# A change to a kernel

A Trainium2 kernel in raw Bass. Each change is traced through the code before it is run; then its result is given, and at the end why.

## The inputs

From the reference program:

~~~python
kernel_name = 'mk_gps_d1_gnn_r8_0f00c7'
~~~

The reference program's inputs, by name, type and shape:

~~~text
x: float32 [1250, 512]
src: int32 [20000]
dst: int32 [20000]
L0_gnn_W: float32 [512, 512]
L0_gnn_b: float32 [512]
L0_mix_Wq: float32 [512, 512]
L0_mix_bq: float32 [512]
L0_mix_Wk: float32 [512, 512]
L0_mix_bk: float32 [512]
L0_mix_Wv: float32 [512, 512]
L0_mix_bv: float32 [512]
L0_mix_Wo: float32 [512, 512]
L0_mix_bo: float32 [512]
L0_ffn_Wq: float32 [512, 512]
L0_ffn_Wgate: float32 [512, 4]
L0_ffn_Wk: float32 [512, 512]
L0_ffn_Wv: float32 [512, 512]
L0_ffn_Wb: float32 [512, 8]
L0_ffn_Wa: float32 [512, 8]
L0_ffn_A_log: float32 [8]
L0_ffn_dt_bias: float32 [8]
L0_ffn_Wg: float32 [512, 512]
L0_ffn_o_norm_weight: float32 [64]
L0_ffn_Wo: float32 [512, 512]
~~~

## The kernel

This version passes the check below. Parts that the changes do not touch are left out, as marked.

~~~python
import concourse.bass as bass
from concourse import mybir
from contextlib import ExitStack
import numpy as np
N, D, H, DH = 1250, 512, 8, 64
P = 125
NT = N // P
KC = D // 128
NE = 20000
EPP = NE // P
E = 4
SLOTS = 2 * N
NCH = SLOTS // P
HH = H // 2
CW = HH * P
WB = 3
SC = 18
SW = NT * SC
PLACES = SC * 128
UC = 16
MAXR = -(-NE // PLACES)
ROUND_STEPS = 10
FILLS = 8
OW = 126
LEVELS = 6
QSEG = [(0, 418), (418, 416), (834, 416)]
G_FLOOR = -110.0
def consts():
# ... lines 29 to 38 left out
    iota = np.tile(np.arange(N, dtype=np.float16), (128, 1))
    return {"ident": np.eye(128, dtype=np.float32), "tri": np.ascontiguousarray(tri), "iota": iota}
def gps_layer(nc, d, out):
    f32, i32, f16 = mybir.dt.float32, mybir.dt.int32, mybir.dt.float16
    ALU = mybir.AluOpType
    ACT = mybir.ActivationFunctionType
    AX = mybir.AxisListType.X
    ctx = ExitStack()
    with ctx:
        def sb(name, shape, dt=f32):
            return ctx.enter_context(nc.sbuf_tensor(name, shape, dt))
        def sem(name):
            return ctx.enter_context(nc.semaphore(name))
        qkv_slots = nc.dram_tensor("qkv_slots", [SLOTS, 3 * D], f32, kind="Internal").ap()
        gb_slots = nc.dram_tensor("gb_slots", [SLOTS, 2 * H], f32, kind="Internal").ap()
        o_slots = nc.dram_tensor("o_slots", [SLOTS, D], f32, kind="Internal").ap()
        x_all = sb("x_all", [P, NT, D])
        xT = sb("xT", [128, KC, N])
        big = sb("big", [128, NT * N])
        cnt = big[0:P, :].rearrange("p (t n) -> p t n", t=NT)
        qT = big[:, 0:KC * N].rearrange("p (k n) -> p k n", k=KC)
        hs = sb("hs", [P, NT, D])
        W = sb("W", [128, 5, KC, D])
        ident = sb("ident_sb", [128, 128])
        tri = sb("tri_sb", [P, (3 + LEVELS + 1) * P])
        iota = sb("iota_sb", [128, N], f16)
        ones = sb("ones", [128, 128])
        onesq = sb("onesq", [P, P])
        zeros16 = sb("zeros16", [P, 512], f16)
        phalf = sb("phalf", [P, 16 + 64])
        b_k, b_v, b_o = (big[0:P, KC * N + n * D:KC * N + (n + 1) * D] for n in range(3))
        b_g = sb("b_g", [P, D])
        b_q = sb("b_q", [128, KC])
        onorm = sb("onorm", [P, DH])
        alog = sb("alog", [P, H])
        dtb = sb("dtb", [P, H])
        wsm = sb("wsm", [128, KC, E + 2 * H])
        ei = sb("ei", [P, 2, EPP], i32)
        ef = sb("ef", [P, 2, EPP])
        stats = sb("stats", [P, NT, 6])
        mv = sb("mv", [P, NT, 2])
        rstd = sb("rstd", [P, NT])
        xn = sb("xn", [P, 2, D])
        tA = sb("tA", [128, 2, D])
        tB = sb("tB", [128, 2, D])
        tC = sb("tC", [128, 2, D])
        rows_all = sb("rows", [128, 6 * D])
        rows = rows_all[0:P, :].rearrange("p (a n) -> p a n", a=2)
        kvbd = sb("kvbd", [128, KC, 128])
        ksbd = sb("ksbd", [128, KC, 2])
        den = sb("den", [P, 2, H])
        dinv = sb("dinv", [P, NT])
        deg = sb("deg", [P, NT])
        xTf = xT[0:P, :, :].rearrange("p k n -> p (k n)")
        over = xTf[:, 0:11 * EPP].rearrange("p (b j) -> p b j", b=11)
        binm = xTf[:, 11 * EPP:21 * EPP].rearrange("p (b j) -> p b j", b=NT)
        seen = xTf[:, 21 * EPP:31 * EPP].rearrange("p (b j) -> p b j", b=NT)
        tAf = tA[0:P, :, :].rearrange("p a n -> p (a n)")
        e_row, e_col, e_loc, e_dst, e_tile, e_rank = (tAf[:, n * EPP:(n + 1) * EPP] for n in range(6))
        e_all = tAf[:, 0:4 * EPP].rearrange("p (a j) -> p a j", a=4)
        tBf = tB[0:P, :, :].rearrange("p a n -> p (a n)")
        e_int = tBf[:, 0:EPP].bitcast(i32)
        e_q = tBf[:, EPP:2 * EPP]
        e_ok = tBf[:, 600:600 + EPP]
        s_tile = tC[:, 1, 0:4 * SC].rearrange("p (w a j) -> p w a j", w=2, a=2)
        s_cols = tBf[:, 800:800 + 4 * UC].rearrange("p (a j) -> p a j", a=4)
        cnt_pb, off_pb, tot_b = (tBf[:, 400 + 16 * n:400 + 16 * n + NT] for n in range(3))
        over_r = tBf[:, 480:480 + MAXR - 1]
        n_max, n_r = tBf[:, 500:501], tBf[:, 502:503]
        rounds = sb("rounds", [P, 1], i32)
        srt = tC[:, 0, 0:2 * SW].rearrange("p (a n) -> p a n", a=2)
        rowsf = rows_all[:, :].bitcast(f16)
        oh_row = rowsf[0:P, 0:2 * 128].rearrange("p (u n) -> p u n", u=2)
        oh_col = rowsf[0:P, 256:256 + 4 * SW].rearrange("p (u n) -> p u n", u=2)
        Wf = W[:, :, :, :].rearrange("p w k n -> p (w k n)").bitcast(f16)
        oh_src = Wf[:, 0:WB * OW].rearrange("p (u n) -> p u n", u=WB)
        oh_dst = Wf[:, WB * OW:WB * (OW + N)].rearrange("p (u n) -> p u n", u=WB)
        TCOLS = ((0, 500), (500, 500), (1000, 250))
        LE, GT, LT = tri[:, 0:P], tri[:, P:2 * P], tri[:, 2 * P:3 * P]
        def level_mask(lv):
            return tri[:, (3 + lv) * P:(4 + lv) * P]
        mask1T = level_mask(LEVELS)
        lg = sb("lg", [P, NT, E + 2 * H])
        rt = big[0:P, 20 * CW:20 * CW + 10 * NT * H].rearrange("p (a t h) -> p a t h", a=10, t=NT)
        sc = sb("sc", [P, E, NT])
        rk = sb("rk", [P, E, NT])
        sel = sb("sel", [P, E, NT])
        pos = sb("pos", [P, E, NT])
        tots = sb("tots", [P, E * NT])
        offs = sb("offs", [P, E * NT])
        one40 = sb("one40", [P, E * NT])
        fst = sb("fst", [P, E, NT])
        t4 = sb("t4", [P, 4, E, NT])
        c_pos = sb("c_pos", [P, 2, NT])
        c_w = sb("c_w", [P, 2, NT])
        c_m = sb("c_m", [P, 2, NT])
        c_f = sb("c_f", [P, 2, NT])
        c_t = sb("c_t", [P, 2, NT])
        sp_t = sb("sp_t", [P, 4, NT])
        posi = sb("posi", [P, 2, NT], i32)
        gb = sb("gb", [P, NT, 2, 2 * H])
        nrm = sb("nrm", [P, 2, 2 * H])
        gbs = sb("gbs", [P, NCH, 2 * H])
        gs = sb("gs", [P, NCH, H])
        gam = sb("gam", [P, NCH, H])
        bet = sb("bet", [P, NCH, H])
        bdec = sb("bdec", [P, NCH, H])
        gtot = sb("gtot", [128, NCH, HH])
        state = sb("state", [128, HH, 2 * DH])
        ktile, qtile, vtile = rows[:, 0, 0:D], rows[:, 0, D:2 * D], rows[:, 0, 2 * D:3 * D]
        kdec = rows[:, 1, 0:D]
        zt = rows[:, 1, D:2 * D]
        ot = rows[:, 1, 2 * D:3 * D]
        sdec = sb("sdec", [128, HH, 2 * DH])
        def cmat(n, half, parts=P):
            at = (n * 2 + half) * CW
            return big[0:parts, at:at + CW].rearrange("p (h i) -> p h i", h=HH)
        RG, BM, DT, AT, PT, TT = range(6)
        BS, RES, T0 = 9, 10, 11
        UU = T0
        def cmat16(n, half):
            at = (12 + n // 2 * 2 + half) * CW + n % 2 * CW // 2
            return big[0:P, at:at + CW // 2].bitcast(f16).rearrange("p (h i) -> p h i", h=HH)
        T16, TT16, B16, AT16 = range(4)
        ident16 = big[0:P, 24 * CW:24 * CW + 64].bitcast(f16)[:, 0:P]
        kT2 = big[:, 16 * CW:17 * CW].rearrange("p (j n) -> p j n", j=HH)
        qT2 = big[:, 17 * CW:18 * CW].rearrange("p (j n) -> p j n", j=HH)
        bank = ctx.enter_context(nc.psum_tensor("bank", [128, 8, 512], f32))
        S = {n: sem(n) for n in (
            "x_loaded", "consts_loaded", "edges_loaded", "bias_loaded", "small_loaded",
            "eps_added", "rstd_done", "xn_done", "xT_psum", "xT_done",
            "proj_psum", "proj_sum", "proj_neg", "proj_exp", "proj_done", "kv_psum", "kv_done",
            "h_psum", "h_done", "att_psum", "att_done", "attT_psum", "attT_done",
            "mix_psum", "mix_done", "mix_added", "filled", "onehots_done", "cells_done", "sort_oh", "sort_used", "sorted", "rounds_done", "off_psum", "counts_ready", "round_step", "scalars", "tile_scalars", "at16_done", "bs_raw",
            "kT_psum", "kT_done", "qT_psum", "qT_done", "ks_psum", "y_ready", "og_done", "s_psum", "state_done",
            "onehots_used", "count_done", "loops_added", "deg_psum", "deg_done",
            "dinv_done", "hs_done", "agg_psum", "agg_sum", "agg_done",
            "logit_psum", "gate_step", "gate_exp", "pos_psum", "pos_ready",
            "f_psum", "f_act", "ss_done", "rn_done", "rows_done",
            "gb_loaded", "gb_ready", "decay_psum", "decay_exp", "scal_done",
            "k_loaded", "q_loaded", "v_loaded", "kdec_done", "sdec_done",
            "o_stored", "mixed", "f_ms", "f_rs", "f_gated", "fT_psum",
            "fT_done", "y_psum", "y_done", "ln_table", "vec_step", "gb_scattered", "vec_order", "ks_dec", "db_raw", "kk_psum", "tt1_done")}
        W_loaded = [sem(f"W{i}_loaded") for i in range(5)]
        HS = {n: [sem(f"{n}{h}") for h in range(2)] for n in (
            "rg_built", "bm_built", "e_psum", "dt_done",
            "kq_psum", "at_raw", "at_done", "pt_done", "a_psum",
            "m_psum", "m_done", "t_psum", "tt_psum", "t_done", "tt_done",
            "z_psum", "z_done", "o_psum", "o_done")}
        scattered, gathered, out_stored = ([sem(f"{n}{b}") for b in range(2)] for n in ("scattered", "gathered", "out_stored"))
        block = ctx.enter_context(nc.Block())
        class Step:
            def __init__(self, eng, s, base=0):
                self.eng, self.s, self.n, self.base = eng, s, 0, base
            def __call__(self, ins):
                self.n += 1
                ins.then_inc(self.s, 1)
                self.eng.wait_ge(self.s, self.base + self.n)
        def tt3(ap):
            return ap.rearrange("p (h e) -> p h e", e=DH)
        def bc(ap, n):
            return ap.unsqueeze(2).broadcast_to([ap.shape[0], ap.shape[1], n])
        def bm(ap, n):
            return ap.unsqueeze(1).broadcast_to([ap.shape[0], n, ap.shape[1]])
        def chunk(ap, c, h):
            return ap[:, bass.ds(c, 1), :].rearrange("p a (j b) -> p b (a j)", b=2)[:, h, :]
        def half(ap, h):
            return ap.rearrange("p (j b e) -> p b j e", b=2, e=DH)[:, h]
        def diag(ap, h):
            q = slice(DH * h, DH * h + DH)
            return ap[q, :, q]
        def prior(eng, s, n):
            if not (isinstance(n, int) and n == 0):
                eng.wait_ge(s, n)
        def settled(eng):
            eng.wait_ge(S["filled"], FILLS)
        def norm_tile(pool, t):
            pool.wait_ge(S["f_ms"], t + 1)
            nc.gpsimd.tensor_tensor(nrm[:, t % 2, 0:H], nrm[:, t % 2, 0:H], phalf[:, 0:H], ALU.pow).then_inc(S["f_rs"], 1)
        def mix_out(dve, V, t):
            dve.wait_ge(S["mix_psum"], t + 1)
            V.tensor_tensor(x_all[:, t, :], bank[0:P, 6 + t % 2, :], x_all[:, t, :], ALU.add).then_inc(S["mix_done"], 1)
            dve.wait_ge(S["mix_done"], t + 1)
            V.tensor_tensor(x_all[:, t, :], x_all[:, t, :], b_o[:, :], ALU.add).then_inc(S["mix_added"], 1)
        def last_sum(dve, V, t):
            dve.wait_ge(S["y_psum"], t + 1)
            if t >= 2:
                dve.wait_ge(out_stored[t % 2], 16 * (t // 2))
            V.tensor_tensor(tC[0:P, t % 2, :], bank[0:P, 6 + t % 2, :], x_all[:, t, :], ALU.add).then_inc(S["y_done"], 1)
        @block.sync
        def _(sp):
            sp.dma_start(x_all[:, :, :], d["x"].rearrange("(t p) d -> p t d", p=P)).then_inc(S["x_loaded"], 16)
            sp.dma_start(ident[:, :], d["ident"]).then_inc(S["consts_loaded"], 16)
# ... lines 232 to 243 left out
            sp.dma_start(wsm[:, :, :], d["wsmall"].rearrange("(k p) n -> p k n", p=128)).then_inc(S["small_loaded"], 16)
            sp.wait_ge(S["counts_ready"], 1)
            for n, name in enumerate(("L0_ffn_Wq", "L0_ffn_Wk", "L0_ffn_Wv", "L0_ffn_Wg", "L0_ffn_Wo")):
                sp.dma_start(W[:, n], d[name].rearrange("(k p) n -> p k n", p=128)).then_inc(W_loaded[n], 16)
# ... lines 248 to 276 left out
        def _(pe):
# ... lines 278 to 280 left out
            def transpose_tiles(src, ready, base, psum_sem, done, banks, at=0):
                for t in range(NT):
                    pe.wait_ge(ready, base + t + 1)
                    if t >= 2 or at:
                        pe.wait_ge(done, at + t - 1)
                    for k in range(KC):
                        last = nc.tensor.transpose(bank[:, banks + t % 2, k * P:(k + 1) * P],
                                                   src(t)[:, k * 128:(k + 1) * 128], ident[0:P, 0:P])
                    last.then_inc(psum_sem, 1)
            def project(dst, t, w):
                for k in range(KC):
                    last = mm(dst, xT[:, k, t * P:(t + 1) * P], W[:, w, k, :], start=(k == 0), stop=(k == KC - 1))
                return last
# ... lines 294 to 300 left out
            def kv_sums(t):
                pe.wait_ge(S["proj_done"], t + 1)
                pe.wait_ge(S["vec_step"], t + 1)
                for c in range(KC):
                    mm(bank[:, 4, c * 128:(c + 1) * 128], tC[0:P, t % 2, c * 128:(c + 1) * 128],
                       xn[:, t % 2, c * 128:(c + 1) * 128], start=False, stop=True, skip_group_check=True)
                for c in range(KC):
                    last = mm(bank[:, 5, c:c + 1], tC[0:P, t % 2, c * 128:(c + 1) * 128], ones[0:P, 0:1],
                              start=False, stop=True, skip_group_check=True)
                last.then_inc(S["kv_psum"], 1)
# ... lines 311 to 336 left out
                project(bank[0:P, 2 + t % 2, :], t, 4).then_inc(S["h_psum"], 1)
            pe.wait_ge(S["kv_done"], 4)
            pe.wait_ge(S["proj_done"], unit)
            pe.wait_ge(W_loaded[3], 16)
            for t in range(NT):
                b = t % 2
                if t >= 2:
                    pe.wait_ge(S["att_done"], t - 1)
                for c in range(KC):
                    mm(bank[0:P, b, c * 128:(c + 1) * 128], qT[:, c, t * P:(t + 1) * P], kvbd[:, c, :], start=True, stop=True)
                if t == 0:
                    pe.wait_ge(S["h_done"], NT)
                for c in range(KC):
                    last = mm(bank[0:P, 2 + b, 2 * c:2 * c + 2], qT[:, c, t * P:(t + 1) * P], ksbd[:, c, :], start=True, stop=True)
                last.then_inc(S["att_psum"], 1)
                pe.wait_ge(S["att_done"], t + 1)
                if t >= 2:
                    pe.wait_ge(S["attT_done"], t - 1)
                for k in range(KC):
                    last = nc.tensor.transpose(bank[:, 4 + b, k * P:(k + 1) * P], tA[0:P, b, k * 128:(k + 1) * 128], ident[0:P, 0:P])
                last.then_inc(S["attT_psum"], 1)
                pe.wait_ge(S["attT_done"], t + 1)
                if t >= 2:
                    pe.wait_ge(S["mix_done"], t - 1)
                for k in range(KC):
                    last = mm(bank[0:P, 6 + b, :], tB[:, b, k * P:(k + 1) * P], W[:, 3, k, :], start=(k == 0), stop=(k == KC - 1))
                last.then_inc(S["mix_psum"], 1)
            pe.wait_ge(S["mix_done"], NT)
            pe.wait_ge(S["cells_done"], 1)
            mm(bank[0:P, 6, 0:NT], LT, cnt_pb, start=True, stop=True)
            mm(bank[0:P, 6, 64:64 + NT], onesq[:, :], cnt_pb, start=True, stop=True).then_inc(S["off_psum"], 1)
            def count_round(r):
                mm(bank[:, 5, :], zeros16[:, 0:128], zeros16[:, :], start=True, stop=True)
                with pe.Fori(0, EPP // UC) as i:
                    for u in range(UC):
                        pe.wait_ge(S["sort_oh"], i * UC + (r * EPP + u + 1))
                        mm(bank[:, 5, 0:2 * SW], oh_row[:, u % 2, :], oh_col[:, u % 2, :], start=False, stop=True,
                           skip_group_check=True).then_inc(S["sort_used"], 1)
                with pe.Fori(0, NT // 2) as i:
                    for p in range(2):
                        pe.wait_ge(S["count_done"], i * 2 + (r * NT + p + 1))
                        for j in range(SC):
                            pe.wait_ge(S["onehots_done"], i * (2 * SC) + (r * NT * SC + p * SC + j + 1))
                            for k, (t0, n) in enumerate(TCOLS):
                                last = mm(bank[0:P, 3 * p + k, 0:n], oh_src[:, j % WB, 0:P], oh_dst[:, j % WB, t0:t0 + n],
                                          start=(j == 0), stop=(j == SC - 1))
                            last.then_inc(S["onehots_used"], 1)
            for s, n in ((S["sort_used"], 2), (S["onehots_used"], WB), (S["count_done"], 2)):
                for _ in range(n):
                    mm(bank[:, 7, 0:128], zeros16[:, 0:128], zeros16[:, 0:128], start=True, stop=True).then_inc(s, 1)
            count_round(0)
            pe.wait_ge(S["rounds_done"], 1)
            n_rounds = pe.value_load(rounds[0:1, 0:1], min_val=1, max_val=MAXR)
            with pe.If(n_rounds > 1):
                with pe.Fori(1, n_rounds) as r:
                    pe.wait_ge(S["count_done"], r * NT + 2)
                    count_round(r)
            pe.wait_ge(S["loops_added"], NT)
            for t in range(NT):
                for s in range(NT):
                    last = mm(bank[0:P, 6, t:t + 1], cnt[:, s, t * P:(t + 1) * P], ones[0:P, 0:1], start=(s == 0), stop=(s == NT - 1))
            last.then_inc(S["deg_psum"], 1)
            pe.wait_ge(S["hs_done"], NT)
            for t in range(NT):
                if t >= 2:
                    pe.wait_ge(S["agg_sum"], t - 1)
                for s in range(NT):
                    last = mm(bank[0:P, t % 2, :], cnt[:, s, t * P:(t + 1) * P], hs[:, s, :], start=(s == 0), stop=(s == NT - 1))
                last.then_inc(S["agg_psum"], 1)
            transpose_tiles(lambda t: xn[:, t % 2, :], S["xn_done"], NT, S["xT_psum"], S["xT_done"], 6, at=NT)
            pe.wait_ge(S["xT_done"], 2 * NT)
            pe.wait_ge(S["small_loaded"], 64)
            pe.wait_ge(S["agg_sum"], NT)
            for t in range(NT):
                n = E + 2 * H
                for k in range(KC):
                    last = mm(bank[0:P, 0, t * n:(t + 1) * n], xT[:, k, t * P:(t + 1) * P], wsm[:, k, :],
                              start=(k == 0), stop=(k == KC - 1))
            last.then_inc(S["logit_psum"], 1)
            pe.wait_ge(S["gate_step"], 1)
            mm(bank[0:P, 1, 0:E * NT], LT, sel[:, :, :].rearrange("p e t -> p (e t)"), start=True, stop=True)
            mm(bank[0:P, 1, 64:64 + E * NT], onesq[:, :], sel[:, :, :].rearrange("p e t -> p (e t)"),
               start=True, stop=True).then_inc(S["pos_psum"], 1)
            for w in range(4):
                pe.wait_ge(W_loaded[w], 32)
            for t in range(NT):
                for w in range(4):
                    if t:
                        pe.wait_ge(S["f_act"], 4 * (t - 1) + w + 1)
                    project(bank[0:P, 2 + w, :], t, w).then_inc(S["f_psum"], 1)
            pe.wait_ge(S["gb_ready"], 1)
            g2 = gs[:, :, :].rearrange("p c h -> p (c h)")
            mm(bank[0:P, 6, 0:NCH * H], LE, g2, start=True, stop=True)
            mm(bank[0:P, 6, 160:160 + NCH * H], GT, g2, start=True, stop=True)
            mm(bank[:, 6, 320:320 + NCH * H], ones[0:P, :], g2, start=True, stop=True).then_inc(S["decay_psum"], 1)
            pe.wait_ge(S["decay_exp"], 1)
            pe.wait_ge(S["f_act"], 4 * NT)
            def exponents(n):
                for h in range(2):
                    pe.wait_ge(HS["rg_built"][h], n + 1)
                    mm(bank[0:P, h, 0:CW], GT, cmat(RG, h).rearrange("p h i -> p (h i)"), start=True, stop=True).then_inc(HS["e_psum"][h], 1)
            def feature_major(n):
                settled(pe)
                prior(pe, S["og_done"], n)
                prior(pe, S["y_ready"], n)
                pe.wait_ge(S["k_loaded"], n * 16 + 16)
                for j in range(HH):
                    last = nc.tensor.transpose(bank[:, 4, j * P:(j + 1) * P], ktile[:, j * 128:(j + 1) * 128], ident[0:P, 0:P])
                last.then_inc(S["kT_psum"], 1)
                settled(pe)
                pe.wait_ge(S["q_loaded"], n * 16 + 16)
                for j in range(HH):
                    last = nc.tensor.transpose(bank[:, 5, j * P:(j + 1) * P], qtile[:, j * 128:(j + 1) * 128], ident[0:P, 0:P])
                last.then_inc(S["qT_psum"], 1)
            def chunk_step(c, more=True):
                pe.wait_ge(S["kT_done"], c + 1)
                pe.wait_ge(S["qT_done"], c + 1)
                for h in range(2):
                    for j in range(HH):
# ... lines 456 to 561 left out
        def _(act):
            A = nc.scalar.activation
            def copy_tiles(at, base):
                for t in range(NT):
                    act.wait_ge(S["xT_psum"], base + t + 1)
                    A(xT[:, :, t * P:(t + 1) * P], bank[:, 6 + t % 2, 0:KC * P].rearrange("p (k n) -> p k n", k=KC),
                      ACT.Copy).then_inc(S["xT_done"], 1)
# ... lines 569 to 579 left out
            for t in range(NT):
                act.wait_ge(S["attT_psum"], t + 1)
                if t >= 2:
                    act.wait_ge(S["mix_psum"], t - 1)
                A(tB[:, t % 2, 0:KC * P], bank[:, 4 + t % 2, 0:KC * P], ACT.Copy).then_inc(S["attT_done"], 1)
            for t in range(NT):
                act.wait_ge(S["onehots_used"], WB + (t + 1) * SC)
                for k, (t0, n) in enumerate(TCOLS):
                    last = A(cnt[:, t, t0:t0 + n], bank[0:P, 3 * (t % 2) + k, 0:n], ACT.Copy)
                last.then_inc(S["count_done"], 1)
            copy_tiles(NT, NT)
            act.wait_ge(S["gate_exp"], 1)
# ... lines 592 to 613 left out
            def decays(n):
                for h in range(2):
                    act.wait_ge(HS["e_psum"][h], n + 1)
                    prior(act, HS["pt_done"][h], n)
                    A(cmat(DT, h).rearrange("p h i -> p (h i)"), bank[0:P, h, 0:CW], ACT.Exp).then_inc(HS["dt_done"][h], 1)
            def feature_major(n):
                flat = lambda a: a.rearrange("p j n -> p (j n)")
                act.wait_ge(S["kT_psum"], n + 1)
                prior(act, S["ks_psum"], n)
                A(flat(kT2), bank[:, 4, 0:CW], ACT.Copy).then_inc(S["kT_done"], 1)
                act.wait_ge(S["qT_psum"], n + 1)
                A(flat(qT2), bank[:, 5, 0:CW], ACT.Copy).then_inc(S["qT_done"], 1)
            def chunk_step(c, more=True):
                for lv in range(1, LEVELS):
                    for h in range(2):
                        act.wait_ge(HS["t_psum"][h], c * (LEVELS - 1) + lv)
                        A(cmat(T0, h) if lv == LEVELS - 1 else cmat16(T16, h),
                          bank[0:P, h, 0:CW].rearrange("p (h i) -> p h i", h=HH), ACT.Copy).then_inc(HS["t_done"][h], 1)
                        act.wait_ge(HS["tt_psum"][h], c * (LEVELS + 1) + lv)
                        A(cmat(TT, h) if lv == LEVELS - 1 else cmat16(TT16, h),
                          bank[0:P, 2 + h, 0:CW].rearrange("p (h i) -> p h i", h=HH), ACT.Copy).then_inc(HS["tt_done"][h], 1)
                if more:
                    decays(c + 1)
                for h in range(2):
                    act.wait_ge(HS["z_psum"][h], c + 1)
                    prior(act, HS["o_psum"][h], c)
                    A(half(zt, h), tt3(bank[0:P, 6 + h, 0:HH * DH]), ACT.Copy).then_inc(HS["z_done"][h], 1)
                if more:
                    feature_major(c + 1)
            decays(0)
            feature_major(0)
            chunk_step(0)
            with act.Fori(1, NCH - 1) as c:
                chunk_step(c)
            chunk_step(NCH - 1, more=False)
            for t in range(NT):
                act.wait_ge(S["fT_psum"], t + 1)
                if t >= 2:
                    act.wait_ge(S["y_psum"], t - 1)
                A(qT[:, t % 2, 0:KC * P], bank[:, 4 + t % 2, 0:KC * P], ACT.Copy).then_inc(S["fT_done"], 1)
        @block.gpsimd
        def _(pool):
            G = nc.gpsimd
            for buf, value in ((ones, 1.0), (onesq, 1.0), (one40, 1.0), (zeros16, 0.0), (phalf, -0.5),
                               (kvbd, 0.0), (ksbd, 0.0), (state, 0.0)):
                G.memset(buf[tuple(slice(None) for _ in buf.shape)], value).then_inc(S["filled"], 1)
            pool.wait_ge(S["filled"], FILLS)
            def rstd_of(n):
                pool.wait_ge(S["eps_added"], n)
                G.tensor_tensor(rstd[:, :], mv[:, :, 1], phalf[:, 0:NT], ALU.pow).then_inc(S["rstd_done"], 1)
            rstd_of(1)
            for u in range(NT):
                pool.wait_ge(S["proj_sum"], u + 1)
                if u >= 2:
                    pool.wait_ge(S["proj_done"], u - 1)
                G.tensor_scalar(tB[0:P, u % 2, :], tA[0:P, u % 2, :], 0.0, None, ALU.min).then_inc(S["proj_neg"], 1)
            for u in range(NT, NT + KC * len(QSEG)):
                n = QSEG[(u - NT) % 3][1]
                pool.wait_ge(S["proj_sum"], u + 1)
                pool.wait_ge(S["proj_done"], u - 1)
                G.tensor_scalar(tB[:, u % 2, 0:n], tA[:, u % 2, 0:n], 0.0, None, ALU.min).then_inc(S["proj_neg"], 1)
            pool.wait_ge(S["counts_ready"], 1)
            for t in range(NT):
                v = cnt[:, t, t * P:(t + 1) * P]
                G.tensor_tensor(v, v, ident[0:P, 0:P], ALU.add).then_inc(S["loops_added"], 1)
            pool.wait_ge(S["deg_done"], 1)
            G.tensor_tensor(dinv[:, :], deg[:, :], phalf[:, 0:NT], ALU.pow).then_inc(S["dinv_done"], 1)
            rstd_of(2)
            pool.wait_ge(S["pos_ready"], 1)
            for t in range(NT):
                for c in range(2):
                    G.indirect_dma_start(gb_slots, bass.IndirectOffsetOnAxis(ap=posi[:, c, t:t + 1], axis=0),
                                         gb[:, t, c, :], None).then_inc(S["gb_scattered"], 16)
            for t in range(NT):
                pool.wait_ge(S["ss_done"], t + 1)
                G.tensor_tensor(nrm[:, t % 2, :], nrm[:, t % 2, :], phalf[:, 0:2 * H], ALU.pow).then_inc(S["rn_done"], 1)
                pool.wait_ge(S["rows_done"], t + 1)
                for c in range(2):
                    G.indirect_dma_start(qkv_slots, bass.IndirectOffsetOnAxis(ap=posi[:, c, t:t + 1], axis=0),
                                         rows[:, t % 2, :], None).then_inc(scattered[t % 2], 16)
            pool.wait_ge(S["scal_done"], 1)
            def chunk_step(c):
                for h in range(2):
                    prior(pool, HS["e_psum"][h], c)
                    G.tensor_tensor(cmat(RG, h), bc(chunk(gs, c, h), P), bm(LE, HH), ALU.mult).then_inc(HS["rg_built"][h], 1)
                for h in range(2):
                    prior(pool, HS["at_raw"][h], c)
                    G.tensor_tensor(cmat(BS, h), bc(chunk(bet, c, h), P), bm(LT, HH), ALU.mult).then_inc(HS["bm_built"][h], 1)
                for h in range(2):
                    settled(pool)
                    prior(pool, HS["pt_done"][h], c)
                    G.tensor_tensor(cmat(BM, h), bc(chunk(bet, c, h), P), bm(LE, HH), ALU.mult).then_inc(HS["bm_built"][h], 1)
                pool.wait_ge(S["k_loaded"], c * 16 + 16)
                prior(pool, S["s_psum"], c)
                G.tensor_tensor(tt3(kdec), tt3(ktile), bc(bdec[:, bass.ds(c, 1), :].rearrange("p a h -> p (a h)"), DH), ALU.mult).then_inc(S["kdec_done"], 1)
                settled(pool)
                prior(pool, S["state_done"], c * 2)
                gj = gtot[:, bass.ds(c, 1), :].rearrange("p a j -> p (a j)")
                G.tensor_tensor(sdec[:, :, :], state[:, :, :], bc(gj, 2 * DH), ALU.mult).then_inc(S["sdec_done"], 1)
                for h in range(2):
                    pool.wait_ge(S["at16_done"], c * 2 + (h + 1))
                    G.tensor_tensor(cmat16(TT16, h), cmat16(AT16, h), bm(mask1T, HH), ALU.mult).then_inc(S["tt1_done"], 1)
                for h in range(2):
                    G.tensor_tensor(cmat(AT, h), cmat(AT, h), bm(ident[0:P, 0:P], HH), ALU.add).then_inc(HS["at_done"][h], 1)
            chunk_step(0)
            with pool.Fori(1, NCH) as c:
                chunk_step(c)
            pool.wait_ge(S["o_stored"], 16 * NCH)
            for t in range(NT):
                if t >= 2:
                    pool.wait_ge(S["mixed"], t - 1)
                for c in range(2):
                    G.indirect_dma_start(rows[:, t % 2, c * D:(c + 1) * D], None, o_slots,
                                         bass.IndirectOffsetOnAxis(ap=posi[:, c, t:t + 1], axis=0)).then_inc(gathered[t % 2], 16)
                if t >= 1:
                    norm_tile(pool, t - 1)
            norm_tile(pool, NT - 1)
        @block.vector
        def _(dve):
            V = nc.vector
# ... lines 734 to 751 left out
            def finish(u, rowsn, n, dst):
                dve.wait_ge(S["proj_exp"], u + 1)
                V.scalar_tensor_tensor(dst, tA[0:rowsn, u % 2, 0:n], 0.0, tB[0:rowsn, u % 2, 0:n],
                                       ALU.max, ALU.add).then_inc(S["proj_done"], 1)
# ... lines 756 to 796 left out
            dve.wait_ge(S["attT_psum"], NT)
            dve.wait_ge(S["mix_psum"], NT)
            dve.wait_ge(S["h_psum"], 2 * NT)
            step(V.tensor_copy(ef[:, :, :], ei[:, :, :]))
# ... lines 801 to 810 left out
            step(V.tensor_tensor_scan(flat(seen), flat(over[:, 0:NT, :]), flat(binm), 0.0, ALU.mult, ALU.add))
            V.tensor_copy(cnt_pb, seen[:, :, EPP - 1]).then_inc(S["cells_done"], 1)
            dve.wait_ge(S["off_psum"], 1)
            step(V.tensor_copy(off_pb, bank[0:P, 6, 0:NT]))
            step(V.tensor_copy(tot_b, bank[0:P, 6, 64:64 + NT]))
            step(V.tensor_reduce(n_max, tot_b, AX, ALU.max))
            step(V.tensor_scalar(over_r, iota[0:P, 1:MAXR], float(PLACES), n_max, ALU.mult, ALU.is_lt))
            step(V.tensor_reduce(n_r, over_r, AX, ALU.add))
            V.tensor_scalar(rounds[:, :], n_r, 1.0, None, ALU.add).then_inc(S["rounds_done"], 1)
            step(V.tensor_tensor(seen[:, :, :], seen[:, :, :], bc(off_pb, EPP), ALU.add))
            step(V.tensor_tensor(seen[:, :, :], seen[:, :, :], binm[:, :, :], ALU.mult))
            step(V.tensor_reduce(e_rank, seen[:, :, :].rearrange("p b j -> p j b"), AX, ALU.add))
            step(V.tensor_scalar(e_rank, e_rank, -1.0, None, ALU.add))
            def count_round(r):
                s2 = Step(dve, S["round_step"], r * ROUND_STEPS)
                s2(V.tensor_copy(e_int, e_rank))
                s2(V.tensor_scalar(e_int, e_int, 7, None, ALU.arith_shift_right))
                s2(V.tensor_copy(e_q, e_int))
                s2(V.scalar_tensor_tensor(e_row, e_q, -128.0, e_rank, ALU.mult, ALU.add))
                s2(V.tensor_scalar(e_ok, e_rank, 0.0, None, ALU.is_ge))
                s2(V.scalar_tensor_tensor(e_ok, e_rank, float(PLACES), e_ok, ALU.is_lt, ALU.mult))
                s2(V.scalar_tensor_tensor(e_col, e_tile, float(SC), e_q, ALU.mult, ALU.add))
                s2(V.scalar_tensor_tensor(e_col, e_col, 1.0, e_ok, ALU.add, ALU.mult))
                s2(V.tensor_scalar(e_col, e_col, -1.0, None, ALU.add))
                V.tensor_scalar(e_rank, e_rank, float(-PLACES), None, ALU.add).then_inc(S["round_step"], 1)
                with dve.Fori(0, EPP // UC) as i:
                    settled(dve)
                    dve.wait_ge(S["round_step"], r * ROUND_STEPS + ROUND_STEPS)
                    dve.wait_ge(S["sort_used"], i * UC + (r * EPP + 2))
                    V.tensor_copy(s_cols[:, :, :], e_all[:, :, bass.ds(i * UC, UC)]).then_inc(S["scalars"], 1)
                    dve.wait_ge(S["scalars"], i + (r * (EPP // UC) + 1))
                    for u in range(UC):
                        w = u % 2
                        dve.wait_ge(S["sort_used"], i * UC + (r * EPP + u + 1))
                        V.tensor_scalar(oh_row[:, w, :], iota[0:P, 0:128], s_cols[:, 0, u:u + 1], None, ALU.is_equal)
                        for a in range(2):
                            last = V.tensor_scalar(oh_col[:, w, a * SW:(a + 1) * SW], iota[0:P, 0:SW], s_cols[:, 1, u:u + 1],
                                                   s_cols[:, 2 + a, u:u + 1], ALU.is_equal, ALU.mult)
                        last.then_inc(S["sort_oh"], 1)
                dve.wait_ge(S["sort_used"], r * EPP + (EPP + 2))
                V.tensor_scalar(srt[:, 0, :], bank[:, 5, 0:SW], -1.0, None, ALU.add).then_inc(S["sorted"], 1)
                V.tensor_copy(srt[:, 1, :], bank[:, 5, SW:2 * SW]).then_inc(S["sorted"], 1)
                with dve.Fori(0, NT // 2) as i:
                    for p in range(2):
                        settled(dve)
                        dve.wait_ge(S["sorted"], r * 2 + 2)
                        dve.wait_ge(S["onehots_used"], i * (2 * SC) + (r * NT * SC + p * SC + 1))
                        V.tensor_copy(s_tile[:, p], srt[:, :, bass.ds(i * (2 * SC) + p * SC, SC)]).then_inc(S["tile_scalars"], 1)
                        dve.wait_ge(S["tile_scalars"], i * 2 + (r * NT + p + 1))
                        for j in range(SC):
                            dve.wait_ge(S["onehots_used"], i * (2 * SC) + (r * NT * SC + p * SC + j + 1))
                            V.tensor_scalar(oh_src[:, j % WB, :], iota[:, 0:OW], s_tile[:, p, 0, j:j + 1], None, ALU.is_equal)
                            V.tensor_scalar(oh_dst[:, j % WB, :], iota[:, :], s_tile[:, p, 1, j:j + 1],
                                            None, ALU.is_equal).then_inc(S["onehots_done"], 1)
                        if not (isinstance(r, int) and r == 0):
                            settled(dve)
                            dve.wait_ge(S["onehots_used"], i * (2 * SC) + (r * NT * SC + (p + 1) * SC + WB))
                            for k, (t0, n) in enumerate(TCOLS):
                                cq = cnt[:, bass.ds(i * 2 + p, 1), t0:t0 + n].rearrange("p a n -> p (a n)")
                                last = V.tensor_tensor(cq, bank[0:P, 3 * p + k, 0:n], cq, ALU.add)
                            last.then_inc(S["count_done"], 1)
            count_round(0)
            dve.wait_ge(S["count_done"], NT + 2)
            dve.wait_ge(S["rounds_done"], 1)
            n_rounds = dve.value_load(rounds[0:1, 0:1], min_val=1, max_val=MAXR)
            with dve.If(n_rounds > 1):
                with dve.Fori(1, n_rounds) as r:
                    count_round(r)
            V.tensor_copy(n_r, n_max).then_inc(S["counts_ready"], 1)
            dve.wait_ge(S["deg_psum"], 1)
            V.tensor_copy(deg[:, :], bank[0:P, 6, 0:NT]).then_inc(S["deg_done"], 1)
            dve.wait_ge(S["dinv_done"], 1)
            for t in range(NT):
                if t == 0:
                    dve.wait_ge(S["h_done"], NT)
                V.tensor_scalar(hs[:, t, :], hs[:, t, :], dinv[:, t:t + 1], None, ALU.mult).then_inc(S["hs_done"], 1)
            for t in range(NT):
                b = t % 2
                dve.wait_ge(S["agg_psum"], t + 1)
                V.scalar_tensor_tensor(tA[0:P, b, :], bank[0:P, b, :], dinv[:, t:t + 1], b_g[:, :],
                                       ALU.mult, ALU.add).then_inc(S["agg_sum"], 1)
                dve.wait_ge(S["agg_sum"], t + 1)
                V.scalar_tensor_tensor(x_all[:, t, :], tA[0:P, b, :], 0.0, x_all[:, t, :],
                                       ALU.max, ALU.add).then_inc(S["agg_done"], 1)
            layer_norm(1, 0)
            dve.wait_ge(S["logit_psum"], 1)
            step(V.tensor_copy(lg[:, :, :], bank[0:P, 0, 0:NT * 20].rearrange("p (t n) -> p t n", t=NT)))
            step(V.tensor_reduce(sp_t[:, 0, :], lg[:, :, 0:E], AX, ALU.max))
            step(V.tensor_tensor(rt[:, 0, :, 0:E], lg[:, :, 0:E], bc(sp_t[:, 0, :], E), ALU.subtract))
            step(V.tensor_scalar(rt[:, 1, :, :], lg[:, :, E:E + H], -1.0, None, ALU.mult))
            step(V.tensor_tensor(rt[:, 5, :, :], lg[:, :, E + H:E + 2 * H], bm(dtb[:, :], NT), ALU.add))
            step(V.tensor_scalar(rt[:, 6, :, :], rt[:, 5, :, :], -1.0, None, ALU.mult))
            V.tensor_tensor(rt[:, 2, :, :], rt[:, 5, :, :], rt[:, 6, :, :], ALU.min).then_inc(S["gate_exp"], 1)
            dve.wait_ge(S["ln_table"], 4)
            V.tensor_scalar(rt[:, 3, :, :], rt[:, 2, :, :], 1.0, None, ALU.add).then_inc(S["gate_exp"], 1)
            dve.wait_ge(S["gate_exp"], 2)
            step(V.tensor_scalar(rt[:, 6, :, :], rt[:, 3, :, :], -1.0, None, ALU.add))
            step(V.tensor_tensor(rt[:, 6, :, :], rt[:, 2, :, :], rt[:, 6, :, :], ALU.subtract))
            step(V.reciprocal(rt[:, 7, :, :], rt[:, 3, :, :]))
            step(V.tensor_tensor(rt[:, 6, :, :], rt[:, 6, :, :], rt[:, 7, :, :], ALU.mult))
            dve.wait_ge(S["ln_table"], 5)
            step(V.tensor_tensor(rt[:, 6, :, :], rt[:, 6, :, :], rt[:, 4, :, :], ALU.add))
            step(V.scalar_tensor_tensor(rt[:, 6, :, :], rt[:, 5, :, :], 0.0, rt[:, 6, :, :], ALU.max, ALU.add))
            step(V.tensor_tensor(rt[:, 6, :, :], rt[:, 6, :, :], bm(rt[:, 9, 0, :], NT), ALU.mult))
            step(V.tensor_scalar(rt[:, 6, :, :], rt[:, 6, :, :], -1.0, G_FLOOR, ALU.mult, ALU.max))
            step(V.tensor_scalar(rt[:, 1, :, :], rt[:, 1, :, :], 1.0, None, ALU.add))
            step(V.reciprocal(rt[:, 8, :, :], rt[:, 1, :, :]))
            step(V.tensor_reduce(sp_t[:, 1, :], rt[:, 0, :, 0:E], AX, ALU.add))
            step(V.reciprocal(sp_t[:, 2, :], sp_t[:, 1, :]))
            step(V.tensor_tensor(sc[:, :, :], rt[:, 0, :, 0:E].rearrange("p t e -> p e t"), bm(sp_t[:, 2, :], E), ALU.mult))
            step(V.memset(rk[:, :, :], 0.0))
            for a in range(E):
                for b in range(a + 1, E):
                    step(V.tensor_tensor(t4[:, 0, 0, :], sc[:, a, :], sc[:, b, :], ALU.is_ge))
                    step(V.tensor_tensor(rk[:, b, :], rk[:, b, :], t4[:, 0, 0, :], ALU.add))
                    step(V.scalar_tensor_tensor(rk[:, a, :], rk[:, a, :], 1.0, t4[:, 0, 0, :], ALU.add, ALU.subtract))
            V.tensor_scalar(sel[:, :, :], rk[:, :, :], 1.5, None, ALU.is_lt).then_inc(S["gate_step"], 1)
            dve.wait_ge(S["gate_step"], 1)
            dve.wait_ge(S["pos_psum"], 1)
            step(V.tensor_copy(tots[:, :], bank[0:P, 1, 64:64 + E * NT]))
            step(V.tensor_tensor_scan(offs[:, :], one40[:, :], tots[:, :], 0.0, ALU.mult, ALU.add))
            step(V.tensor_tensor(offs[:, :], offs[:, :], tots[:, :], ALU.subtract))
            pf = pos[:, :, :].rearrange("p e t -> p (e t)")
            step(V.tensor_tensor(pf, bank[0:P, 1, 0:E * NT], offs[:, :], ALU.add))
            of = offs[:, :].rearrange("p (e t) -> p e t", e=E)[:, :, 0:1].broadcast_to([P, E, NT])
            step(V.tensor_tensor(fst[:, :, :], pos[:, :, :], of, ALU.is_equal))
            for c in range(2):
                step(V.tensor_scalar(t4[:, 0], rk[:, :, :], float(c), None, ALU.is_equal))
# ... lines 939 to 973 left out
            def decay_beta(n):
                for h in range(2):
                    dve.wait_ge(HS["dt_done"][h], n + 1)
                    dve.wait_ge(HS["bm_built"][h], n * 2 + 1)
                    V.tensor_tensor(cmat(BS, h), cmat(DT, h), cmat(BS, h), ALU.mult).then_inc(S["bs_raw"], 1)
                for h in range(2):
                    dve.wait_ge(S["bs_raw"], n * 2 + (h + 1))
                    dve.wait_ge(HS["bm_built"][h], n * 2 + 2)
                    V.tensor_tensor(cmat(DT, h), cmat(DT, h), cmat(BM, h), ALU.mult).then_inc(S["db_raw"], 1)
# ... lines 983 to 1058 left out
_SHARED = ("x", "src", "dst")
def kernel(**inputs):
# ... lines 1061 to 1070 left out
    for name, v in a.items():
        v = np.ascontiguousarray(v)
        arrays["in_" + name] = v
        d[name] = nc.dram_tensor("in_" + name, v.shape, mybir.dt.from_np(v.dtype), kind="ExternalInput").ap()
    out = nc.dram_tensor("out_0", (N, D), mybir.dt.float32, kind="ExternalOutput").ap()
# ... lines 1076 to 1079 left out
~~~

## The check

Each version is built for the chip and then run in the instruction-level simulator with its race detector on. The run must end, and the outputs must be finite and agree with the reference within bounds. A version can fail by a data race, a semaphore race, a deadlock, NaN or inf, wrong values, a read of memory that it has not written, or a refusal by the build. The simulator fills memory that was never written with NaN and refuses most reads of bytes that still belong to an earlier tile.

## Change 1, to the kernel above

~~~diff
--- before.py
+++ after.py
@@ -113,6 +113,7 @@
         Wf = W[:, :, :, :].rearrange("p w k n -> p (w k n)").bitcast(f16)
         oh_src = Wf[:, 0:WB * OW].rearrange("p (u n) -> p u n", u=WB)
         oh_dst = Wf[:, WB * OW:WB * (OW + N)].rearrange("p (u n) -> p u n", u=WB)
+        csum = xTf[:, 0:N]
         TCOLS = ((0, 500), (500, 500), (1000, 250))
         LE, GT, LT = tri[:, 0:P], tri[:, P:2 * P], tri[:, 2 * P:3 * P]
         def level_mask(lv):
@@ -171,7 +172,7 @@
             "h_psum", "h_done", "att_psum", "att_done", "attT_psum", "attT_done",
             "mix_psum", "mix_done", "mix_added", "filled", "onehots_done", "cells_done", "sort_oh", "sort_used", "sorted", "rounds_done", "off_psum", "counts_ready", "round_step", "scalars", "tile_scalars", "at16_done", "bs_raw",
             "kT_psum", "kT_done", "qT_psum", "qT_done", "ks_psum", "y_ready", "og_done", "s_psum", "state_done",
-            "onehots_used", "count_done", "loops_added", "deg_psum", "deg_done",
+            "onehots_used", "count_done", "loops_added", "deg_psum", "deg_done", "sums_done", "count_seen",
             "dinv_done", "hs_done", "agg_psum", "agg_sum", "agg_done",
             "logit_psum", "gate_step", "gate_exp", "pos_psum", "pos_ready",
             "f_psum", "f_act", "ss_done", "rn_done", "rows_done",
@@ -391,11 +392,11 @@
                 with pe.Fori(1, n_rounds) as r:
                     pe.wait_ge(S["count_done"], r * NT + 2)
                     count_round(r)
+            pe.wait_ge(S["counts_ready"], 1)
+            for t in range(NT):
+                last = mm(bank[0:P, 6, t:t + 1], csum[:, t * P:(t + 1) * P], ones[0:P, 0:1], start=True, stop=True)
+            last.then_inc(S["deg_psum"], 1)
             pe.wait_ge(S["loops_added"], NT)
-            for t in range(NT):
-                for s in range(NT):
-                    last = mm(bank[0:P, 6, t:t + 1], cnt[:, s, t * P:(t + 1) * P], ones[0:P, 0:1], start=(s == 0), stop=(s == NT - 1))
-            last.then_inc(S["deg_psum"], 1)
             pe.wait_ge(S["hs_done"], NT)
             for t in range(NT):
                 if t >= 2:
@@ -672,6 +673,13 @@
                 pool.wait_ge(S["proj_sum"], u + 1)
                 pool.wait_ge(S["proj_done"], u - 1)
                 G.tensor_scalar(tB[:, u % 2, 0:n], tA[:, u % 2, 0:n], 0.0, None, ALU.min).then_inc(S["proj_neg"], 1)
+            pool.wait_ge(S["mix_psum"], NT)
+            pool.wait_ge(S["count_done"], 2 + 1)
+            G.memset(csum, 0.0).then_inc(S["sums_done"], 1)
+            for t in range(NT):
+                pool.wait_ge(S["count_done"], 2 + t + 1)
+                pool.wait_ge(S["sums_done"], t + 1)
+                G.tensor_tensor(csum, csum, cnt[:, t, :], ALU.add).then_inc(S["sums_done"], 1)
             pool.wait_ge(S["counts_ready"], 1)
             for t in range(NT):
                 v = cnt[:, t, t * P:(t + 1) * P]
@@ -865,12 +873,15 @@
                         if not (isinstance(r, int) and r == 0):
                             settled(dve)
                             dve.wait_ge(S["onehots_used"], i * (2 * SC) + (r * NT * SC + (p + 1) * SC + WB))
+                            dve.wait_ge(S["count_done"], i * 2 + (r * NT + p + 2))
                             for k, (t0, n) in enumerate(TCOLS):
                                 cq = cnt[:, bass.ds(i * 2 + p, 1), t0:t0 + n].rearrange("p a n -> p (a n)")
+                                V.tensor_tensor(csum[:, t0:t0 + n], bank[0:P, 3 * p + k, 0:n], csum[:, t0:t0 + n], ALU.add)
                                 last = V.tensor_tensor(cq, bank[0:P, 3 * p + k, 0:n], cq, ALU.add)
                             last.then_inc(S["count_done"], 1)
             count_round(0)
             dve.wait_ge(S["count_done"], NT + 2)
+            dve.wait_ge(S["sums_done"], NT + 1)
             dve.wait_ge(S["rounds_done"], 1)
             n_rounds = dve.value_load(rounds[0:1, 0:1], min_val=1, max_val=MAXR)
             with dve.If(n_rounds > 1):
@@ -878,7 +889,7 @@
                     count_round(r)
             V.tensor_copy(n_r, n_max).then_inc(S["counts_ready"], 1)
             dve.wait_ge(S["deg_psum"], 1)
-            V.tensor_copy(deg[:, :], bank[0:P, 6, 0:NT]).then_inc(S["deg_done"], 1)
+            V.tensor_scalar(deg[:, :], bank[0:P, 6, 0:NT], 1.0, None, ALU.add).then_inc(S["deg_done"], 1)
             dve.wait_ge(S["dinv_done"], 1)
             for t in range(NT):
                 if t == 0:
~~~

### Trace

1. The hunks, in order.
- `csum = xTf[:, 0:N]`: a view of fp32 columns 0..1249 of `xT`, partitions 0..124. No new SBUF.
- Two semaphores, `sums_done` and `count_seen`.
- PE: ten degree matmuls into bank 6 from `csum`, after `counts_ready`. The wait on `loops_added` now follows them.
- Pool: waits on `mix_psum` and `count_done`, a memset of `csum`, then ten adds of `cnt[:, t, :]`.
- Vector, rounds r>=1: an extra `count_done` wait and three adds from PSUM into `csum`.
- Vector: a `sums_done` wait for NT+1 after round 0.
- `deg` is read with +1.0.

2. Whose bytes does `csum` take? `over` covers floats 0..1759 of `xTf`, `binm` 1760..3359, `seen` 3360..4959. `csum` (0..1249) lies within `over` alone. The last printed read of `over` is the scan `step(V.tensor_tensor_scan(flat(seen), flat(over[:, 0:NT, :]), ...))`. After it come `seen`, `binm`, and the `e_*` views in `tA`/`tB`. The rounds read nothing in `xTf` but `csum`. Lines 801 to 810 are left out but stand before that scan.

3. Can the Pool memset reach `over` before the scan has read it? Pool waits `count_done` >= 3. PE's dummy matmuls give 1 and 2. The third increment is ACT's, after `onehots_used` >= 3+18 = 21. That takes PE through 18 real steps, each behind `onehots_done`, which Vector raises only after sorting. Sorting comes after the scan, itself waited on by `step`. The older PE reads of `xT` in the projections are covered by `pool.wait_ge(S["mix_psum"], NT)` and by the same chain. The memset is ordered.

4. Pool trips. Memset: `sums_done` = 1. t=0: waits count_done >= 3, sums_done >= 1; the add makes 2. t=5: waits 8 and 6; makes 7. t=9: waits 12 and 10; makes 11. ACT raises `count_done` to t+3 on the last copy of tile t, and ACT is strict FIFO, so all three `TCOLS` pieces are in `cnt[:, t, :]`. Every read-modify-write of `csum` waits for the previous one. Each Q7 core also stays in its own partitions. The first read of `csum` follows the memset, so no NaN or leftover enters.

5. Can another increment satisfy Pool's count waits? In round 0, Vector skips its own `count_done` increment through `isinstance(r, int) and r == 0`. For r>=1 it increments, but only past `dve.wait_ge(S["sums_done"], NT + 1)`, value 11, which the last Pool add gives. Pool's waits at 3..12 are thus over. PE's two increments precede its one-hot work and therefore ACT's first. Each value has one possible source.

6. Is there a cycle? Pool needs PE, ACT and Vector in round 0, and none of them waits on Pool there beyond `filled`, long reached. Vector then needs `sums_done` 11, which Pool gives without `counts_ready`. PE meanwhile waits on `rounds_done`, raised before the sorting. After the rounds Vector raises `counts_ready`; PE does the degree sums and Pool adds the loops independently. PE then waits `loops_added` 10. Vector waits `deg_psum`, Pool waits `deg_done`. Nothing loops back.

7. Rounds r>=1. At r=1, i=0, p=0 the new wait is 0+10+0+2 = 12, the value after round 0. At i=2, p=1 it is 4+10+1+2 = 17, which is 12 plus the five tiles finished. At i=4, p=1 it is 21, before the last tile raises it to 22. At r=2 the first is 22. Does this guard the `csum` chain? The Trainium skill on VectorE says its DRAIN does not make a read-after-write on that engine safe without a semaphore. Here every tile's `csum` pieces are read only after the previous tile's final instruction completed. Within a tile, the pieces 0..499, 500..999, 1000..1249 do not overlap. The wait is exactly what closes the hazard.

8. PSUM in those adds: `bank[0:P, 3 * p + k, 0:n]` is read twice, one PSUM input per instruction. PE has filled it, per the wait on `onehots_used` at `(p + 1) * SC + WB`. PE reuses the bank after `count_done`, which is attached to the last `cq` add behind both reads. ACT has no part after round 0. The operands are fp32 and the output is in SBUF.

9. Does Vector's later write of `cnt` or `csum` meet Pool's reads? `sums_done` 11 stands between. Pool's diagonal update waits `counts_ready`, which follows every round.

10. PE's new read: `pe.wait_ge(S["counts_ready"], 1)`. That increment sits on a Vector copy issued behind the `sums_done` wait and behind all rounds. Is the last `csum` add of the last round complete by then? Its tile ends with `last`, and Vector's queue is strict FIFO, with the next operation held until the pipe empties; the increment fires at the copy's completion. Pool's writes are covered by the `sums_done` wait transitively.

11. Bank 6: its previous readers, `off_pb` and `tot_b`, are `step`ped before `rounds_done`. Each degree matmul has K=125, M=125, one column, with `start=True, stop=True`. Bits cleared by a later `start` lose nothing, since no column accumulates. All ten columns stay.

12. Value: formerly deg[t*125+j] was the sum over s and p of `cnt[p, s, t*125+j]` with identity on tile s=t, adding exactly one. Now `csum[p, n]` is the sum over s without loops, PE sums p, and `tensor_scalar` adds 1.0. These are small integers, exact in fp32. In rounds r>=1 the same PSUM tiles go into both `cnt` and `csum`, so nothing is dropped or doubled.

13. Aggregation still needs the loops: `pe.wait_ge(S["loops_added"], NT)` remains before it. Later ACT overwrites `xT` in `copy_tiles(NT, NT)` after `xT_psum`, which PE raises behind the degree matmuls; the Vector work feeding it also needed `deg_psum`. The old sums are finished.

14. Build matters: the names count 96 in `S`, 5 in `W_loaded`, 38 in `HS` and 6 in the pairs, 145; two more make 147. `count_seen` is never used, harmlessly. Pool operands are SBUF only, 2-D [125, 1250], all alike.

15. Weighing: no fault was found. The riskiest access is Vector's `csum` update across tiles and after Pool's sums, closed by `dve.wait_ge(S["count_done"], i * 2 + (r * NT + p + 2))` and `dve.wait_ge(S["sums_done"], NT + 1)`. The forecast is that the version should pass.

Verdict before the run: it passes the check (chance of passing: 90 in 100).

### Result

The version passed the check. It also gave the right result on a Trainium2 chip.

## Why change 1 passed

A near version failed with a data race:

~~~text
RaceCondition: Single-core race (core 0)
WRITE(W) without proper synchronization with prior op READ(W) which is PE instruction #1161, but this WRITE is only synchronized with PE instructions through #1160. The current op is SDMA packets on HWDGE queue of SP (qSPDynamicHW) engines 0,1,2,3,4,5,6,7,8,9,10,11,12,13,14,15 (#23 on engine 0).
Prior Instruction I-1493 :  PE Matmult wait:S[counts_ready]>=1 out=[dt.float32@bank_set+3072:[[4096, 125], [1, 1]]] in=[dt.float32@ones_set:[[128, 125], [1, 1]], dt.float32@W_set+6144:[[10240, 125], [1, 125]]] start_tensor_calc=True stop_tensor_calc=True tile_size=(128, 128) tile_position=(0, 0) 
[cut]
~~~

From that version to this one:

~~~diff
--- before.py
+++ after.py
@@ -114,5 +114,5 @@
         oh_src = Wf[:, 0:WB * OW].rearrange("p (u n) -> p u n", u=WB)
         oh_dst = Wf[:, WB * OW:WB * (OW + N)].rearrange("p (u n) -> p u n", u=WB)
-        csum = W[0:P, 3, :, :].rearrange("p k n -> p (k n)")[:, 0:N]
+        csum = xTf[:, 0:N]
         TCOLS = ((0, 500), (500, 500), (1000, 250))
         LE, GT, LT = tri[:, 0:P], tri[:, P:2 * P], tri[:, 2 * P:3 * P]
@@ -676,5 +676,5 @@
             pool.wait_ge(S["mix_psum"], NT)
             pool.wait_ge(S["count_done"], 2 + 1)
-            G.memset(csum, 1.0).then_inc(S["sums_done"], 1)
+            G.memset(csum, 0.0).then_inc(S["sums_done"], 1)
             for t in range(NT):
                 pool.wait_ge(S["count_done"], 2 + t + 1)
@@ -874,4 +874,5 @@
                             settled(dve)
                             dve.wait_ge(S["onehots_used"], i * (2 * SC) + (r * NT * SC + (p + 1) * SC + WB))
+                            dve.wait_ge(S["count_done"], i * 2 + (r * NT + p + 2))
                             for k, (t0, n) in enumerate(TCOLS):
                                 cq = cnt[:, bass.ds(i * 2 + p, 1), t0:t0 + n].rearrange("p a n -> p (a n)")
@@ -889,5 +890,5 @@
             V.tensor_copy(n_r, n_max).then_inc(S["counts_ready"], 1)
             dve.wait_ge(S["deg_psum"], 1)
-            V.tensor_copy(deg[:, :], bank[0:P, 6, 0:NT]).then_inc(S["deg_done"], 1)
+            V.tensor_scalar(deg[:, :], bank[0:P, 6, 0:NT], 1.0, None, ALU.add).then_inc(S["deg_done"], 1)
             dve.wait_ge(S["dinv_done"], 1)
             for t in range(NT):
~~~

The place most easily broken is the home of `csum`, because PE now reads it after `counts_ready`. SP waits for that same value, `sp.wait_ge(S["counts_ready"], 1)`, and then loads the five FFN weights over all of `W`.

The near version had `csum = W[0:P, 3, :, :]...`. Slot 3 starts at float 3*4*512 = 6144, the printed `W_set+6144`. Its output, `bank_set+3072`, is bank 6, column 0: the first degree matmul. The message calls the SP DMA's WRITE(W) synchronised with PE only through #1160, while the read is #1161. Both sides start from one increment and nothing orders them. The weight load named is likely `L0_ffn_Wg` (n = 3).

`csum = xTf[:, 0:N]` removes the clash. The next printed writer of `xT` is ACT's `copy_tiles(NT, NT)`. It waits for `xT_psum`, which PE raises in `transpose_tiles` behind the degree matmuls. The earlier user, `over`, has been scanned before sorting starts. The deciding rule comes from the code and the message: a wait that releases both reader and overwriter orders neither.

The message does not show the near version's other differences. The `memset` of 1.0 would add 125 per column after the partition sum, not 1. The missing `count_done` wait is no fault by the code: between the `csum` updates of two tiles Vector already waits on `tile_scalars`, raised by its own later copy into `s_tile`.

The trace in hindsight. The forecast was right. Steps 2 and 13 decide it: the bytes are free, and their next overwriter stands behind the degree matmuls. Step 15 ranked Vector's `csum` updates as riskiest; the near version's run failed instead on where `csum` lay.

Step 10 is false in "with the next operation held until the pipe empties". By the skill page on VectorE a next op that is not held starts earlier, and this copy, whose operands start in the same quadrant as those before it, is not held. DRAIN is no visibility fence either. The simulator pass does not settle that order on silicon.

Step 7 is false in "The wait is exactly what closes the hazard", and step 15 repeats it. Before each tile's adds Vector has waited on `tile_scalars`, whose copy it issues after the previous tile's adds, and on `onehots_used` for one-hots it built after them. The new `count_done` wait is redundant.

The semaphore count recounts to 96+5+38+6 = 145, then 147; the waits 12, 17, 21 and 22 also hold.

To carry over. When a new scratch view aliases a buffer that is reloaded later, find the next writer of those bytes and check that it waits for the last reader's completion, not for the same increment that releases the reader.
